# A change to a kernel

A Trainium2 kernel in raw Bass. Each change is traced through the code before it is run; then its result is given, and at the end why.

## The inputs

From the reference program:

~~~python
kernel_name = 'mk_gnn_preln_d1_gnn_r8_870089'
_drawn_inputs = setup_inputs
def setup_inputs(seed: int=0):
    np.random.seed(seed)
    _w = jnp.asarray
    def _rec_inputs():
        import jax
        import jax.numpy as jnp
        _gk = jax.random.key(seed)
        x = -0.000202 + 1 * jax.random.normal(jax.random.fold_in(_gk, 1), (6250, 128), jnp.float32)
        src = jax.random.randint(jax.random.fold_in(_gk, 2), (200000,), 0, 6250, jnp.int32)
        dst = jnp.minimum((6250 * jax.random.uniform(jax.random.fold_in(_gk, 3), (200000,)) ** 2.0).astype(jnp.int32), 49999)
        _o = jnp.argsort(dst, stable=True)
        src = src[_o]
        dst = dst[_o]
        edge_type_30 = jax.random.randint(jax.random.fold_in(_gk, 12), (200000,), 0, 30, jnp.int32)
        return (x, src, dst, edge_type_30)
    x, src, dst, edge_type_30 = _rec_inputs()
    def _L0_gnn_setup():
        import jax, jax.numpy as jnp
        import numpy as np
        N_NODES = 6250
        N_EDGES = 75000
        D_IN = 128
        D_OUT = 128
        NUM_REL = 10
        key = jax.random.key(seed)
        k_x, k_ei, k_et, k_w, k_b = jax.random.split(key, 5)
        x = jax.random.normal(k_x, (N_NODES, D_IN), dtype=jnp.float32)
        edge_index = jax.random.randint(k_ei, (2, N_EDGES), 0, N_NODES, dtype=jnp.int64)
        edge_types = jax.random.randint(k_et, (N_EDGES,), 0, 3 * NUM_REL, dtype=jnp.int64)
        bound = 1.0 / np.sqrt(D_IN)
        W = jax.random.uniform(k_w, (3, D_IN, D_OUT), minval=-bound, maxval=bound, dtype=jnp.float32)
        b = jax.random.uniform(k_b, (3, D_OUT), minval=-bound, maxval=bound, dtype=jnp.float32)
        return {'x': x, 'edge_index': edge_index, 'edge_types': edge_types, 'W': W, 'b': b}
    _L0_gnn_all = _L0_gnn_setup()
    _L0_gnn_in = {k: v for k, v in _L0_gnn_all.items() if k in ('W', 'b')}
    del _L0_gnn_all
    return {'x': x, 'src': src, 'dst': dst, 'edge_type_30': edge_type_30, 'L0_gnn_W': _L0_gnn_in['W'], 'L0_gnn_b': _L0_gnn_in['b']}
def setup_inputs(seed=0):
    import zlib
    import numpy as np
    out = dict(_drawn_inputs(seed))
    spreads = {}
    factors = {'L0_gnn_b': 3.052}
    for name, (base, spread) in spreads.items():
        noise = np.random.default_rng([zlib.crc32(name.encode()), seed]).standard_normal(out[name].shape)
        drawn = base * np.exp(spread * noise) if base else spread * noise
        out[name] = jnp.asarray(drawn.astype(out[name].dtype))
    for name, factor in factors.items():
        out[name] = (out[name] * factor).astype(out[name].dtype)
    return out
~~~

## The kernel

This version passes the check below. Parts that the changes do not touch are left out, as marked.

~~~python
from contextlib import ExitStack
import concourse.bass as bass
from concourse import mybir
F32 = mybir.dt.float32
BF16 = mybir.dt.bfloat16
I32 = mybir.dt.int32
ALU = mybir.AluOpType
ACT = mybir.ActivationFunctionType
AX_X = mybir.AxisListType.X
# ... lines 10 to 16 stand in the diff
def kernel_body(
    nc: bass.Bass,
    x: bass.AP,
    src: bass.AP,
    dst: bass.AP,
    edge_type: bass.AP,
# ... lines 23 to 25 left out
):
    N, D = x.shape
    E = src.shape[0]
    R = W.shape[0]
    RD = R * D
    BLOCKS = -(-N // P)
    NPAD = BLOCKS * P
    LAST_ROWS = N - (BLOCKS - 1) * P
    TILES = -(-E // P)
    LAST_EDGES = E - (TILES - 1) * P
    GROUPS = TILES // GROUP
    TAIL = TILES - GROUPS * GROUP
    assert GROUPS % RING == 0 and 0 < TAIL < GROUP and D == P and EARLY < RING
    EARLY_TILES = EARLY * GROUP
    assert EARLY_TILES <= P
    ALL = BLOCKS + EARLY_TILES
    SLABS = -(-TILES // P)
    FULL_SLABS = TILES // P
# ... lines 44 to 50 stand in the diff
    SLABS_E = -(-SLABS // TPP)
    assert BLOCKS % XCH == 0
# ... lines 53 to 60 stand in the diff
        def set_of(slot):
            return SETS - 1 if slot % RING == RING - 1 else slot % RING % 2
        def rows_of(w):
            if w < BLOCKS:
                return x_sb[:, w, :]
            return msg[:, (w - BLOCKS) // GROUP, (w - BLOCKS) % GROUP, 0:D]
        def sb(name, shape, dt):
            return ctx.enter_context(nc.sbuf_tensor(name, shape, dt))
        def ps(name, shape, dt=F32):
            return ctx.enter_context(nc.psum_tensor(name, shape, dt))
        def sem(name):
            return ctx.enter_context(nc.semaphore(name))
        x_sb = sb("x_sb", [P, BLOCKS, D], F32)
# ... lines 74 to 89 left out
        src_rows = sb("src_rows", [P, SLABS, P], I32)
        dst_rows = sb("dst_rows", [P, SLABS, P], I32)
        type_rows = sb("type_rows", [P, SLABS, P], I32)
        rel_rows = sb("rel_rows", [P, SLABS, P], F32)
        row_rows = rel_rows
        first_src = sb("first_src", [P, P], F32)
        first_type = sb("first_type", [P, P], F32)
        early_idx = sb("early_idx", [P, EARLY_TILES], I32)
        over = sb("over", [P, 2, EARLY_TILES], F32)
        of_rel = sb("of_rel", [P, R, EARLY_TILES], F32)
        idx_ring = sb("idx_ring", [P, RING, GROUP], I32)
        dstf_rows = type_rows[:, :, :].bitcast(F32)
        row_idx = src_rows[:, :, :].rearrange("p s e -> p (s e)")
        dst_col = dst_rows[:, :, :].rearrange("p s e -> p (s e)").bitcast(F32)
        tile_min = sb("tile_min", [P, SLABS], F32)
        tile_max = sb("tile_max", [P, SLABS], F32)
        NG = GROUPS + 1
        PER_SLAB = P // GROUP
        assert GROUPS == FULL_SLABS * PER_SLAB + REST_TILES // GROUP
        slab_ends = sb("slab_ends", [SLABS, 2, PER_SLAB + 1], F32)
        edge_ends = sb("edge_ends", [1, 2, NG], F32)
        ends_int = sb("ends_int", [1, 2, NG], I32)
        win_ends = sb("win_ends", [1, 2, NG], I32)
        win_count = sb("win_count", [1, NG], F32)
        extras = sb("extras", [1, NG], F32)
# ... lines 115 to 120 stand in the diff
        msg = sb("msg", [P, RING, GROUP, DA], F32)
        sums = sb("sums", [P, BLOCKS, DA], F32)
        deg = sb("deg", [P, BLOCKS], F32)
        rdeg = sb("rdeg", [P, BLOCKS], F32)
# ... lines 125 to 131 stand in the diff
        first_landed = sem("first_landed")
        first_made = sem("first_made")
        first_turned = sem("first_turned")
        early_idx_made = sem("early_idx_made")
        over_made = sem("over_made")
        of_rel_made = sem("of_rel_made")
        early_landed = [sem(f"early_landed{e}") for e in range(EARLY)]
        early_part = sem("early_part")
        early_added = sem("early_added")
        early_chosen = sem("early_chosen")
        iota_seeded = sem("iota_seeded")
        rows_landed = sem("rows_landed")
        dst_landed = sem("dst_landed")
# ... lines 145 to 147 left out
        iota_made = sem("iota_made")
        rows_made = sem("rows_made")
        rows_turned = sem("rows_turned")
        rows_copied = sem("rows_copied")
        b_steps = sem("b_steps")
        ends_made = sem("ends_made")
# ... lines 154 to 164 left out
        edges_turned = sem("edges_turned")
        edges_copied = sem("edges_copied")
        ends_turned = sem("ends_turned")
        ends_reduced = sem("ends_reduced")
        ends_landed = sem("ends_landed")
        plan_steps = sem("plan_steps")
        plan_made = sem("plan_made")
        ones_set = sem("ones_set")
        sums_zeroed = sem("sums_zeroed")
        gathered = [sem(f"gathered{i}") for i in range(RING)]
        tail_gathered = sem("tail_gathered")
        groups_begun = sem("groups_begun")
        idx_copied = sem("idx_copied")
        slots_free = sem("slots_free")
        first_added = sem("first_added")
        extra_added = sem("extra_added")
        onehot_made = sem("onehot_made")
        first_summed = sem("first_summed")
        extra_made = sem("extra_made")
        extra_summed = sem("extra_summed")
        rdeg_made = sem("rdeg_made")
        mean_made = sem("mean_made")
        mean_scaled = sem("mean_scaled")
        result_made = sem("result_made")
# ... lines 189 to 194 left out
        def edge_loads(eng, sb_rows, dram, s0, twice, landed):
            eng.dma_start(sb_rows[:, s0:FULL_SLABS, :],
                          dram[s0 * P * P:FULL_SLABS * P * P].rearrange("(s p e) -> p s e", p=P, e=P)).then_inc(landed, 16)
            rest = FULL_SLABS * P * P
            eng.dma_start(sb_rows[0:REST_TILES, FULL_SLABS, :],
                          dram[rest:rest + REST_TILES * P].rearrange("(p e) -> p e", e=P)).then_inc(landed, 16)
            last = dram[E - LAST_EDGES:E].rearrange("(a e) -> a e", a=1)
            eng.dma_start(sb_rows[REST_TILES:REST_TILES + 1, FULL_SLABS, 0:LAST_EDGES], last).then_inc(landed, 16)
            if twice:
                eng.dma_start(sb_rows[REST_TILES:REST_TILES + 1, FULL_SLABS, LAST_EDGES:2 * LAST_EDGES],
                              last).then_inc(landed, 16)
        assert 2 * LAST_EDGES == P
        @block.sync
        def _(sp):
            for rows, dram in ((src_rows, src), (type_rows, edge_type)):
                sp.dma_start(rows[:, 0, :], dram[0:P * P].rearrange("(p e) -> p e", e=P)).then_inc(first_landed, 16)
            for c in range(CH):
                w0, w1 = CHUNKS[c]
                if c < CH - 1:
                    sp.dma_start(x_sb[:, w0:w1, :], x_blocks[:, w0:w1, :]).then_inc(x_landed[c], 16)
                else:
                    sp.dma_start(x_sb[:, w0:w1 - 1, :], x_blocks[:, w0:w1 - 1, :]).then_inc(x_landed[c], 16)
                    sp.dma_start(x_sb[0:LAST_ROWS, w1 - 1, :], x[N - LAST_ROWS:N, :]).then_inc(x_landed[c], 16)
# ... lines 218 to 227 left out
            sp.wait_ge(ends_reduced, 4)
            for m in range(2):
                n = FULL_SLABS * PER_SLAB
                sp.dma_start(edge_ends[0:1, m, 0:n], slab_ends[0:FULL_SLABS, m, 0:PER_SLAB]).then_inc(ends_landed, 16)
                sp.dma_start(edge_ends[0:1, m, n:GROUPS],
                             slab_ends[FULL_SLABS:SLABS, m, 0:GROUPS - n]).then_inc(ends_landed, 16)
                sp.dma_start(edge_ends[0:1, m, GROUPS:NG],
                             slab_ends[FULL_SLABS:SLABS, m, PER_SLAB:PER_SLAB + 1]).then_inc(ends_landed, 16)
            for c in range(CH):
                sp.wait_ge(result_made, c + 1)
                w0, w1 = c * XCH, (c + 1) * XCH
                if c < CH - 1:
                    sp.dma_start(out_blocks[:, w0:w1, :], x_sb[:, w0:w1, :]).then_inc(result_stored, 16)
                else:
                    sp.dma_start(out_blocks[:, w0:w1 - 1, :], x_sb[:, w0:w1 - 1, :]).then_inc(result_stored, 16)
                    sp.dma_start(out[N - LAST_ROWS:N, :], x_sb[0:LAST_ROWS, w1 - 1, :]).then_inc(result_stored, 16)
            sp.wait_ge(result_stored, 16 * (CH + 1))
        @block.gpsimd
        def _(pool):
            pool.memset(ident[:, :], 0.0).then_inc(ident_made, 1)
# ... lines 248 to 260 stand in the diff
                    rows_of(BLOCKS + t), None, x,
                    bass.IndirectOffsetOnAxis(ap=early_idx[:, t:t + 1], axis=0)).then_inc(early_landed[t // GROUP], 16)
            def gather(slot, j, rows, landed):
                pool.indirect_dma_start(
                    msg[0:rows, slot, j, 0:D], None, table,
                    bass.IndirectOffsetOnAxis(ap=idx_ring[0:rows, slot, j:j + 1], axis=0)).then_inc(landed, 16)
            for i in range(YBUF):
                pool.wait_ge(y_stored[i], 16 * len(range(i, BLOCKS, YBUF)))
            for s in range(EARLY, RING):
                pool.wait_ge(idx_copied, s - EARLY + 1)
                for j in range(GROUP):
                    gather(s, j, P, gathered[s])
            with pool.Fori(1, GROUPS // RING) as r:
                for s in range(RING):
                    pool.wait_ge(idx_copied, r * RING + s + 1 - EARLY)
                    pool.wait_ge(slots_free, (r - 1) * RING + s + 1)
                    pool.sem_inc(groups_begun, 1)
                    for j in range(GROUP):
                        gather(s, j, P, gathered[s])
            pool.wait_ge(idx_copied, GROUPS + 1 - EARLY)
            pool.wait_ge(slots_free, GROUPS - RING + 1)
            for j in range(TAIL):
                gather(0, j, P if j < TAIL - 1 else LAST_EDGES, tail_gathered)
        @block.scalar
        def _(act):
            for i in range(3):
                act.dma_start(b3[i:i + 1, :], b.rearrange("(a g) f -> a (g f)", a=1)).then_inc(b_landed, 16)
            act.dma_start(w_sb[:, :, :], W.rearrange("g k f -> k g f")).then_inc(w_landed, 16)
            def root(c):
# ... lines 290 to 295 stand in the diff
                    if w == (w0 if c < CH else w1 - 2):
                        root(c + 1)
                if w < ALL:
                    act.wait_ge(turned, w + 1)
# ... lines 300 to 305 left out
                if 0 <= v < BLOCKS:
                    if v >= YBUF:
                        act.wait_ge(y_stored[v % YBUF], 16 * (v // YBUF))
                    act.activation(y_sb[:, v % YBUF, :], ps_y[v % 2][:, :], ACT.Copy).then_inc(y_copied, 1)
                if v >= BLOCKS:
# ... lines 311 to 321 stand in the diff
                        act.activation(idx_ring[:, s, :], row_idx[:, s * GROUP:(s + 1) * GROUP],
                                       ACT.Copy).then_inc(idx_copied, 1)
            with act.Fori(1, GROUPS // RING) as r:
                for s in range(RING):
                    act.wait_ge(slots_free, (r - 1) * RING + s + 1)
                    act.activation(idx_ring[:, s, :], row_idx[:, bass.ds((r * RING + s) * GROUP, GROUP)],
# ... lines 328 to 343 stand in the diff
                        last = pe.transpose(ps_e[k % 2][:, i * P:(i + 1) * P], rows[:, k * TPP + i, :], ident[:, :])
                    last.then_inc(turned_sem, 1)
            def turn_ends():
                pe.wait_ge(edges_copied, SLABS_E)
                for m, ends in enumerate((tile_min, tile_max)):
                    pe.transpose(ps_e[m][0:SLABS, 0:P], ends[:, :], ident[:, :]).then_inc(ends_turned, 1)
# ... lines 350 to 355 stand in the diff
                    pe.wait_ge(centred, w + 1)
                    if w >= 2:
                        pe.wait_ge(relu_made, w - 1)
                    pe.transpose(ps_t[w % 2][:, :], normed[:, w % NBUF, :], ident[:, :]).then_inc(turned, 1)
                if w >= 1:
# ... lines 361 to 365 left out
                    if v >= BLOCKS + 2:
                        pe.wait_ge(early_chosen, v - 1 - BLOCKS)
                    pe.matmul(ps_y[v % 2][:, :], ones3[:, :], b_split[:, :], start=True, stop=False)
                    pe.wait_ge(relu_made, v + 1)
                    pe.matmul(ps_y[v % 2][:, :], hT[:, v % 2, :], w_sb[:, :, :].rearrange("k g f -> k (g f)"),
                              start=False, stop=True).then_inc(projected, 1)
                if w == ROWS_AT * XCH:
# ... lines 373 to 408 stand in the diff
                for s in range(RING):
                    sum_windows(r * RING + s, s, gathered[s], (r if s < EARLY else r + 1) * (16 * GROUP), GROUP, P)
            sum_windows(GROUPS, 0, tail_gathered, 16 * TAIL, TAIL, LAST_EDGES)
        @block.vector
        def _(dve):
            dve.memset(sums[:, 0:HALF, :], 0.0).then_inc(sums_zeroed, 1)
            dve.wait_ge(first_landed, 32)
            dve.tensor_copy(first_src[:, :], src_rows[:, 0, :]).then_inc(first_made, 1)
            dve.tensor_copy(first_type[:, :], type_rows[:, 0, :]).then_inc(first_made, 1)
            dve.wait_ge(first_turned, 1)
            dve.tensor_copy(early_idx[:, :], ps_e[0][:, 0:EARLY_TILES]).then_inc(early_idx_made, 1)
            dve.wait_ge(first_turned, 2)
            for i in range(2):
                dve.tensor_scalar(over[:, i, :], ps_e[1][:, 0:EARLY_TILES], float((i + 1) * REL_EDGE), None,
                                  ALU.is_ge).then_inc(over_made, 1)
            dve.wait_ge(over_made, 2)
            dve.tensor_scalar(of_rel[:, 0, :], over[:, 0, :], -1.0, 1.0, ALU.mult, ALU.add).then_inc(of_rel_made, 1)
            dve.tensor_tensor(of_rel[:, 1, :], over[:, 0, :], over[:, 1, :], ALU.subtract).then_inc(of_rel_made, 1)
            dve.tensor_copy(of_rel[:, 2, :], over[:, 1, :]).then_inc(of_rel_made, 1)
            dve.memset(ones3[:, :], 1.0).then_inc(b_steps, 1)
            def bias_rows():
                dve.wait_ge(b_landed, 48)
                dve.wait_ge(ident_made, 2)
                dve.tensor_copy(b_part[:, 0, :], b3[:, :]).then_inc(b_steps, 1)
                dve.wait_ge(b_steps, 2)
                dve.tensor_tensor(b_rest[:, :], b3[:, :], b_part[:, 0, :], ALU.subtract).then_inc(b_steps, 1)
                dve.wait_ge(b_steps, 3)
                dve.tensor_copy(b_part[:, 1, :], b_rest[:, :]).then_inc(b_steps, 1)
                dve.wait_ge(b_steps, 4)
                dve.tensor_tensor(b_part[:, 2, :], b_rest[:, :], b_part[:, 1, :], ALU.subtract).then_inc(b_steps, 1)
                dve.wait_ge(b_steps, 5)
                dve.tensor_scalar(b_sum[:, :], b_part[:, 0, :], ident[0:3, 0:1], None, ALU.mult).then_inc(b_steps, 1)
                for i in (1, 2):
                    dve.wait_ge(b_steps, 5 + i)
                    dve.scalar_tensor_tensor(out=b_sum[:, :], in0=b_part[:, i, :], scalar=ident[0:3, i:i + 1],
                                             in1=b_sum[:, :], op0=ALU.mult, op1=ALU.add).then_inc(b_steps, 1)
                dve.wait_ge(b_steps, 8)
                dve.tensor_copy(b_split[:, :], b_sum[:, :]).then_inc(b_steps, 1)
            def row_stats(w):
                dve.bn_stats(stats[:, w, :], rows_of(w)).then_inc(stats_made, 1)
            def variances(c):
                w0, w1 = CHUNKS[c]
                dve.wait_ge(stats_made, w1)
                for w in range(w0, w1):
                    dve.bn_aggr(mv[:, w, :], stats[:, w, :]).then_inc(mv_made, 1)
                dve.wait_ge(mv_made, w1)
                dve.tensor_scalar(var_eps[:, w0:w1], mv[:, w0:w1, 1], EPS, None, ALU.add).then_inc(var_made, 1)
            def rows_arrived(c):
                if c < CH:
                    dve.wait_ge(x_landed[c], 16 if c < CH - 1 else 32)
                else:
                    dve.wait_ge(early_landed[c - CH], 16 * GROUP)
            def norm_stats(c):
                rows_arrived(c)
                for w in range(*CHUNKS[c]):
                    row_stats(w)
                variances(c)
            def roots(c):
                w0, w1 = CHUNKS[c]
                dve.wait_ge(std_made, c + 1)
                dve.reciprocal(rstd[:, w0:w1], std[:, w0:w1]).then_inc(rstd_made, 1)
                dve.wait_ge(rstd_made, c + 1)
            def norm_rows(w):
                if w >= NBUF:
                    dve.wait_ge(turned, w - NBUF + 1)
                dve.tensor_scalar(normed[:, w % NBUF, :], rows_of(w), mv[:, w, 0:1], rstd[:, w:w + 1],
                                  ALU.subtract, ALU.mult).then_inc(centred, 1)
            def norm(c):
                roots(c)
                for w in range(*CHUNKS[c]):
                    norm_rows(w)
            def choose(t):
                v = BLOCKS + t
                dve.wait_ge(early_part, t + 1)
                for g in range(1, R):
                    dve.scalar_tensor_tensor(
                        out=rows_of(v), in0=ps_y[v % 2][:, g * D:(g + 1) * D], scalar=of_rel[:, g, t:t + 1],
# ... lines 486 to 513 stand in the diff
                    turned_ends = ps_e[m][0:SLABS, 0:P]
                    dve.tensor_reduce(slab_ends[:, m, 0:PER_SLAB], turned_ends.rearrange("s (g j) -> s g j", j=GROUP),
                                      AX_X, op).then_inc(ends_reduced, 1)
# ... lines 517 to 569 stand in the diff
                dve.tensor_tensor(
                    to, dst_col[:, bass.ds(g * GROUP, GROUP)].unsqueeze(2).to_broadcast([P, GROUP, P]),
                    iota[:, bass.ds(w * P, P)].unsqueeze(1).to_broadcast([P, GROUP, P]),
                    ALU.is_equal).then_inc(made, 1)
            def add(bank, w, added):
                where = sums[:, bass.ds(w, 1), :].rearrange("p a f -> p (a f)")
                dve.tensor_tensor(where, where, bank, ALU.add).then_inc(added, 1)
            def add_windows(g, slot):
                first = load_first(g)
                count = dve.value_load(plan[0:1, bass.ds(g, 1), 1:2], min_val=1, max_val=BLOCKS)
                dve.wait_ge(first_summed, g + 1)
                add(ps_first[set_of(slot)], first, first_added)
                with dve.If(count > 1):
                    before = dve.value_load(plan[0:1, bass.ds(g, 1), 2:3], min_val=0, max_val=NG * BLOCKS)
                    with dve.Fori(1, count) as i:
                        w = nc.s_assert_within(first + i, 0, BLOCKS - 1, skip_runtime_bounds_check_because=
                                               "the plan's windows end at the last one: the dst behind it are clamped")
                        one_hots(onehot_x[:, :, :], g, w, extra_made)
                        dve.wait_ge(extra_summed, before + i)
# ... lines 589 to 618 stand in the diff
    import numpy as _np
    import concourse.bacc as _bacc
    from concourse import mybir as _mybir
# ... lines 622 to 635 left out
~~~

## The check

Each version is built for the chip and then run in the instruction-level simulator with its race detector on. The run must end, and the outputs must be finite and agree with the reference within bounds. A version can fail by a data race, a semaphore race, a deadlock, NaN or inf, wrong values, a read of memory that it has not written, or a refusal by the build. The simulator fills memory that was never written with NaN and refuses most reads of bytes that still belong to an earlier tile.

## Change 1, to the kernel above

~~~diff
--- before.py
+++ after.py
@@ -10,7 +10,7 @@
 P = 128
 GROUP = 8
 RING = 13
-EARLY = 6
+EARLY = 7
 REL_EDGE = 10
 EPS = 1e-5
 YBUF = 4
@@ -44,7 +44,7 @@
     REST_TILES = TILES - FULL_SLABS * P - 1
     DA = D + 1
     NBUF = 8
-    ROWS_AT, DST_AT, ENDS_AT = 3, 5, 6
+    ROWS_AT, DST_AT, ENDS_AT = 4, 5, 6
     DVE_SHARE = 2
     TPP = 4
     XCH = 7
@@ -53,8 +53,11 @@
     CH = BLOCKS // XCH
     CHUNKS = [(c * XCH, (c + 1) * XCH) for c in range(CH)]
     CHUNKS += [(BLOCKS + e * GROUP, BLOCKS + (e + 1) * GROUP) for e in range(EARLY)]
+    FINISH_FROM = GROUPS - RING
+    FINISH_BLOCKS = (CH - 1) * XCH
     HALF = BLOCKS // 2
     LAG = 3
+    SUM_AT = LAG + 2
     table = nc.dram_tensor("node_table", (R * NPAD, D), F32, kind="Internal").ap()
     with ExitStack() as ctx:
         SETS = 3
@@ -115,6 +118,8 @@
         extras_upto = sb("extras_upto", [1, NG], F32)
         zeros1 = sb("zeros1", [1, NG], F32)
         plan = sb("plan", [1, NG, 3], I32)
+        least_window = sb("least_window", [1, 1], F32)
+        finish_early = sb("finish_early", [1, 1], I32)
         iota = sb("iota", [P, NPAD], F32)
         onehot = sb("onehot", [P, SETS, GROUP, P], F32)
         onehot_x = sb("onehot_x", [P, GROUP, P], F32)
@@ -125,7 +130,7 @@
         ps_t = [ps(f"ps_t{i}", [P, P]) for i in range(2)]
         ps_y = [ps(f"ps_y{i}", [P, RD]) for i in range(2)]
         ps_e = [ps(f"ps_e{i}", [P, TPP * P]) for i in range(2)]
-        ps_first = [bank[:, 0:DA] for bank in (ps_y[0], ps_y[1], ps_e[0])]
+        ps_first = [bank[:, 0:DA] for bank in (ps_e[0], ps_e[1], ps_y[0])]
         ps_x = ps("ps_x", [P, DA])
         x_landed = [sem(f"x_landed{c}") for c in range(CH)]
         pads_set = sem("pads_set")
@@ -248,13 +253,12 @@
             pool.wait_ge(ident_made, 1)
             pool.affine_select(out=ident[:, :], in_=ident[:, :], compare_op=ALU.not_equal, fill=1.0,
                                base=0, pattern=[[-1, P]], channel_multiplier=1).then_inc(ident_made, 1)
+            pool.iota(iota[:, 0:XCH * P], [[1, XCH * P]], base=0, channel_multiplier=0,
+                      allow_small_or_imprecise_dtypes=True).then_inc(iota_seeded, 1)
             pool.memset(x_sb[:, BLOCKS - 1, :], 0.0).then_inc(pads_set, 1)
             for rows in (src_rows, dst_rows, type_rows):
                 pool.memset(rows[:, FULL_SLABS, :], 0).then_inc(pads_set, 1)
             pool.memset(msg[:, :, :, D:DA], 1.0).then_inc(ones_set, 1)
-            pool.memset(sums[:, HALF:BLOCKS, :], 0.0).then_inc(sums_zeroed, 1)
-            pool.iota(iota[:, 0:XCH * P], [[1, XCH * P]], base=0, channel_multiplier=0,
-                      allow_small_or_imprecise_dtypes=True).then_inc(iota_seeded, 1)
             pool.wait_ge(early_idx_made, 1)
             for t in range(EARLY_TILES):
                 pool.indirect_dma_start(
@@ -290,6 +294,16 @@
                 w0, w1 = CHUNKS[c]
                 act.wait_ge(var_made, c + 1)
                 act.activation(std[:, w0:w1], var_eps[:, w0:w1], ACT.Sqrt).then_inc(std_made, 1)
+            def copy_turned(k, to, turned_sem, copied_sem):
+                if 0 <= k < SLABS_E:
+                    k0 = k * TPP * P
+                    n = min(TPP * P, SLABS * P - k0)
+                    act.wait_ge(turned_sem, k + 1)
+                    act.activation(to[:, k0:k0 + n], ps_e[k % 2][:, 0:n], ACT.Copy).then_inc(copied_sem, 1)
+            act.wait_ge(iota_seeded, 1)
+            for c in range(1, CH):
+                act.add(iota[:, c * XCH * P:(c + 1) * XCH * P], iota[:, 0:XCH * P],
+                        float(c * XCH * P)).then_inc(iota_made, 1)
             root(0)
             for w in range(ALL + 1):
                 for c, (w0, w1) in enumerate(CHUNKS[:-1]):
@@ -311,11 +325,8 @@
                     act.wait_ge(of_rel_made, R)
                     act.activation(rows_of(v), ps_y[v % 2][:, 0:D], ACT.Copy,
                                    scale=of_rel[:, 0, v - BLOCKS:v - BLOCKS + 1]).then_inc(early_part, 1)
-                if XCH <= w < 2 * XCH - 1:
-                    act.wait_ge(iota_seeded, 1)
-                    c = w - XCH + 1
-                    act.add(iota[:, c * XCH * P:(c + 1) * XCH * P], iota[:, 0:XCH * P],
-                            float(c * XCH * P)).then_inc(iota_made, 1)
+                copy_turned(w - ROWS_AT * XCH, row_idx, rows_turned, rows_copied)
+                copy_turned(w - DST_AT * XCH, dst_col, edges_turned, edges_copied)
                 if w == BLOCKS - 1:
                     act.wait_ge(rows_copied, SLABS_E)
                     for s in range(EARLY, RING):
@@ -328,16 +339,16 @@
                                    ACT.Copy).then_inc(idx_copied, 1)
             act.wait_ge(slots_free, GROUPS - RING + 1)
             act.activation(idx_ring[:, 0, 0:TAIL], row_idx[:, GROUPS * GROUP:TILES], ACT.Copy).then_inc(idx_copied, 1)
-            act.wait_ge(rdeg_made, 2)
             for c in range(CH):
+                act.wait_ge(rdeg_made, 2 if c < CH - 1 else 4)
                 for w in range(c * XCH + DVE_SHARE, (c + 1) * XCH):
                     last = act.activation(sums[:, w, 0:D], sums[:, w, 0:D], ACT.Relu, scale=rdeg[:, w:w + 1])
                 last.then_inc(mean_made, 1)
         @block.tensor
         def _(pe):
             pe.wait_ge(ident_made, 2)
-            def turn(rows, turned_sem, copied_sem):
-                for k in range(SLABS_E):
+            def turn(k, rows, turned_sem, copied_sem):
+                if 0 <= k < SLABS_E:
                     if k >= 2:
                         pe.wait_ge(copied_sem, k - 1)
                     for i in range(min(TPP, SLABS - k * TPP)):
@@ -350,6 +361,29 @@
             pe.wait_ge(first_made, 2)
             for i, rows in enumerate((first_src, first_type)):
                 pe.transpose(ps_e[i][:, 0:P], rows[:, :], ident[:, :]).then_inc(first_turned, 1)
+            def sum_tiles(to, onehots, slot, tiles, last_rows):
+                for j in range(tiles):
+                    rows = P if j < tiles - 1 else last_rows
+                    last = pe.matmul(to, onehots[0:rows, j, :], msg[0:rows, slot, j, :],
+                                     start=(j == 0), stop=(j == tiles - 1))
+                return last
+            def sum_windows(g, slot, landed, level, tiles, last_rows):
+                pe.wait_ge(onehot_made, g + 1)
+                pe.wait_ge(landed, level)
+                sum_tiles(ps_first[set_of(slot)], onehot[:, set_of(slot), :, :], slot, tiles, last_rows).then_inc(
+                    first_summed, 1)
+                count = pe.value_load(plan[0:1, bass.ds(g, 1), 1:2], min_val=1, max_val=BLOCKS)
+                with pe.If(count > 1):
+                    before = pe.value_load(plan[0:1, bass.ds(g, 1), 2:3], min_val=0, max_val=NG * BLOCKS)
+                    with pe.Fori(1, count) as i:
+                        pe.wait_ge(extra_made, before + i)
+                        sum_tiles(ps_x[:, :], onehot_x, slot, tiles, last_rows).then_inc(extra_summed, 1)
+            def sum_early(s):
+                if s == 0:
+                    pe.wait_ge(plan_made, 1)
+                    pe.wait_ge(ones_set, 1)
+                    pe.wait_ge(ends_reduced, 4)
+                sum_windows(s, s, early_chosen, (s + 1) * GROUP, GROUP, P)
             pe.wait_ge(w_landed, 16)
             for w in range(ALL + 1):
                 if w < ALL:
@@ -373,36 +407,18 @@
                     pe.wait_ge(early_idx_made, 1)
                     pe.wait_ge(over_made, 2)
                     pe.wait_ge(rows_made, 3)
-                    turn(row_rows, rows_turned, rows_copied)
+                turn(w - ROWS_AT * XCH, row_rows, rows_turned, rows_copied)
                 if w == DST_AT * XCH:
                     pe.wait_ge(rows_copied, SLABS_E)
                     pe.wait_ge(ends_made, 1)
-                    turn(dstf_rows, edges_turned, edges_copied)
+                turn(w - DST_AT * XCH, dstf_rows, edges_turned, edges_copied)
                 if w == ENDS_AT * XCH:
                     pe.wait_ge(ends_made, 3)
                     turn_ends()
-            def sum_tiles(to, onehots, slot, tiles, last_rows):
-                for j in range(tiles):
-                    rows = P if j < tiles - 1 else last_rows
-                    last = pe.matmul(to, onehots[0:rows, j, :], msg[0:rows, slot, j, :],
-                                     start=(j == 0), stop=(j == tiles - 1))
-                return last
-            def sum_windows(g, slot, landed, level, tiles, last_rows):
-                pe.wait_ge(onehot_made, g + 1)
-                pe.wait_ge(landed, level)
-                sum_tiles(ps_first[set_of(slot)], onehot[:, set_of(slot), :, :], slot, tiles, last_rows).then_inc(
-                    first_summed, 1)
-                count = pe.value_load(plan[0:1, bass.ds(g, 1), 1:2], min_val=1, max_val=BLOCKS)
-                with pe.If(count > 1):
-                    before = pe.value_load(plan[0:1, bass.ds(g, 1), 2:3], min_val=0, max_val=NG * BLOCKS)
-                    with pe.Fori(1, count) as i:
-                        pe.wait_ge(extra_made, before + i)
-                        sum_tiles(ps_x[:, :], onehot_x, slot, tiles, last_rows).then_inc(extra_summed, 1)
-            pe.wait_ge(plan_made, 1)
-            pe.wait_ge(ones_set, 1)
-            pe.wait_ge(early_chosen, EARLY_TILES)
-            for s in range(EARLY):
-                sum_windows(s, s, early_chosen, (s + 1) * GROUP, GROUP, P)
+                e, j = divmod(w - BLOCKS - LAG, GROUP)
+                if j == 0 and 1 <= e < EARLY:
+                    sum_early(e - 1)
+            sum_early(EARLY - 1)
             for s in range(EARLY, RING):
                 sum_windows(s, s, gathered[s], 16 * GROUP, GROUP, P)
             with pe.Fori(1, GROUPS // RING) as r:
@@ -486,28 +502,27 @@
                         in1=rows_of(v), op0=ALU.mult, op1=ALU.add).then_inc(early_added if g < R - 1 else early_chosen, 1)
                     if g < R - 1:
                         dve.wait_ge(early_added, (R - 2) * t + g)
-            def edge_rows():
-                dve.wait_ge(rows_landed, 16 * 6)
-                dve.tensor_scalar(rel_rows[:, :, :], type_rows[:, :, :], float(2 * REL_EDGE), None,
-                                  ALU.is_ge).then_inc(rows_made, 1)
-                dve.wait_ge(rows_made, 1)
-                dve.scalar_tensor_tensor(out=rel_rows[:, :, :], in0=type_rows[:, :, :], scalar=float(REL_EDGE),
-                                         in1=rel_rows[:, :, :], op0=ALU.is_ge, op1=ALU.add).then_inc(rows_made, 1)
-                dve.wait_ge(rows_made, 2)
-                dve.scalar_tensor_tensor(out=row_rows[:, :, :], in0=rel_rows[:, :, :], scalar=float(NPAD),
-                                         in1=src_rows[:, :, :], op0=ALU.mult, op1=ALU.add).then_inc(rows_made, 1)
-            def copy_turned(to, turned_sem, copied_sem):
-                for k in range(SLABS_E):
-                    k0 = k * TPP * P
-                    n = min(TPP * P, SLABS * P - k0)
-                    dve.wait_ge(turned_sem, k + 1)
-                    dve.tensor_copy(to[:, k0:k0 + n], ps_e[k % 2][:, 0:n]).then_inc(copied_sem, 1)
-            def tile_ends():
-                dve.wait_ge(dst_landed, 16 * 4)
-                dve.tensor_copy(dstf_rows[:, :, :], dst_rows[:, :, :]).then_inc(ends_made, 1)
-                dve.wait_ge(ends_made, 1)
-                dve.tensor_reduce(tile_min[:, :], dstf_rows[:, :, :], AX_X, ALU.min).then_inc(ends_made, 1)
-                dve.tensor_reduce(tile_max[:, :], dstf_rows[:, :, :], AX_X, ALU.max).then_inc(ends_made, 1)
+            def edge_rows(step):
+                if step == 0:
+                    dve.wait_ge(rows_landed, 16 * 6)
+                    dve.tensor_scalar(rel_rows[:, :, :], type_rows[:, :, :], float(2 * REL_EDGE), None,
+                                      ALU.is_ge).then_inc(rows_made, 1)
+                if step == 1:
+                    dve.wait_ge(rows_made, 1)
+                    dve.scalar_tensor_tensor(out=rel_rows[:, :, :], in0=type_rows[:, :, :], scalar=float(REL_EDGE),
+                                             in1=rel_rows[:, :, :], op0=ALU.is_ge, op1=ALU.add).then_inc(rows_made, 1)
+                if step == 2:
+                    dve.wait_ge(rows_made, 2)
+                    dve.scalar_tensor_tensor(out=row_rows[:, :, :], in0=rel_rows[:, :, :], scalar=float(NPAD),
+                                             in1=src_rows[:, :, :], op0=ALU.mult, op1=ALU.add).then_inc(rows_made, 1)
+            def tile_ends(step):
+                if step == 0:
+                    dve.wait_ge(dst_landed, 16 * 4)
+                    dve.tensor_copy(dstf_rows[:, :, :], dst_rows[:, :, :]).then_inc(ends_made, 1)
+                    dve.wait_ge(ends_made, 1)
+                    dve.tensor_reduce(tile_min[:, :], dstf_rows[:, :, :], AX_X, ALU.min).then_inc(ends_made, 1)
+                if step == 1:
+                    dve.tensor_reduce(tile_max[:, :], dstf_rows[:, :, :], AX_X, ALU.max).then_inc(ends_made, 1)
             def group_ends():
                 for m, op in enumerate((ALU.min, ALU.max)):
                     dve.wait_ge(ends_turned, m + 1)
@@ -517,53 +532,25 @@
                     t0 = REST_TILES + 1 - TAIL
                     dve.tensor_reduce(slab_ends[:, m, PER_SLAB:PER_SLAB + 1], turned_ends[:, t0:t0 + TAIL],
                                       AX_X, op).then_inc(ends_reduced, 1)
-            bias_rows()
-            norm_stats(0)
-            for c in range(CH):
-                norm_stats(c + 1)
-                norm(c)
-                if c == ROWS_AT - 1:
-                    edge_rows()
-                if c == ROWS_AT:
-                    copy_turned(row_idx, rows_turned, rows_copied)
-                if c == DST_AT - 1:
-                    tile_ends()
-                if c == DST_AT:
-                    copy_turned(dst_col, edges_turned, edges_copied)
-                if c == ENDS_AT:
-                    group_ends()
-            for c in range(CH, CH + EARLY):
-                roots(c)
-                if c + 1 < CH + EARLY:
-                    rows_arrived(c + 1)
-                for j, w in enumerate(range(*CHUNKS[c])):
-                    norm_rows(w)
-                    if c + 1 < CH + EARLY:
-                        if j < GROUP // 2:
-                            row_stats(CHUNKS[c + 1][0] + 2 * j)
-                            row_stats(CHUNKS[c + 1][0] + 2 * j + 1)
-                        if j == GROUP // 2:
-                            variances(c + 1)
-                    if w - BLOCKS >= LAG:
-                        choose(w - BLOCKS - LAG)
-            for t in range(EARLY_TILES - LAG, EARLY_TILES):
-                choose(t)
+            plan_count = [0]
             def step(ins):
                 plan_count[0] += 1
                 ins.then_inc(plan_steps, 1)
                 dve.wait_ge(plan_steps, plan_count[0])
-            plan_count = [0]
-            dve.wait_ge(ends_landed, 6 * 16)
-            step(dve.tensor_scalar(ends_int[:, :, :], edge_ends[:, :, :], 0.0, float(N - 1), ALU.max, ALU.min))
-            step(dve.tensor_scalar(win_ends[:, :, :], ends_int[:, :, :], P.bit_length() - 1, None,
-                                   ALU.logical_shift_right))
-            step(dve.tensor_tensor(extras[:, :], win_ends[:, 1, :], win_ends[:, 0, :], ALU.subtract))
-            step(dve.memset(zeros1[:, :], 0.0))
-            step(dve.tensor_tensor_scan(extras_upto[:, :], extras[:, :], zeros1[:, :], 0.0, ALU.add, ALU.add))
-            step(dve.tensor_copy(plan[:, :, 0], win_ends[:, 0, :]))
-            step(dve.tensor_scalar(plan[:, :, 1], extras[:, :], 1.0, None, ALU.add))
-            step(dve.tensor_tensor(plan[:, :, 2], extras_upto[:, :], extras[:, :], ALU.subtract))
-            dve.sem_inc(plan_made, 1)
+            def make_plan():
+                dve.wait_ge(ends_landed, 6 * 16)
+                step(dve.tensor_scalar(ends_int[:, :, :], edge_ends[:, :, :], 0.0, float(N - 1), ALU.max, ALU.min))
+                step(dve.tensor_scalar(win_ends[:, :, :], ends_int[:, :, :], P.bit_length() - 1, None,
+                                       ALU.logical_shift_right))
+                step(dve.tensor_tensor(extras[:, :], win_ends[:, 1, :], win_ends[:, 0, :], ALU.subtract))
+                step(dve.memset(zeros1[:, :], 0.0))
+                step(dve.tensor_tensor_scan(extras_upto[:, :], extras[:, :], zeros1[:, :], 0.0, ALU.add, ALU.add))
+                step(dve.tensor_copy(plan[:, :, 0], win_ends[:, 0, :]))
+                step(dve.tensor_scalar(plan[:, :, 1], extras[:, :], 1.0, None, ALU.add))
+                step(dve.tensor_tensor(plan[:, :, 2], extras_upto[:, :], extras[:, :], ALU.subtract))
+                step(dve.tensor_reduce(least_window[:, :], win_ends[:, 0, FINISH_FROM:NG], AX_X, ALU.min))
+                step(dve.tensor_scalar(finish_early[:, :], least_window[:, :], float(FINISH_BLOCKS), None, ALU.is_ge))
+                dve.sem_inc(plan_made, 1)
             def load_first(g):
                 return dve.value_load(plan[0:1, bass.ds(g, 1), 0:1], min_val=0, max_val=BLOCKS - 1)
             def one_hots(to, g, w, made):
@@ -589,30 +576,84 @@
                         dve.wait_ge(first_added, g + 1)
                         add(ps_x[:, :], w, extra_added)
                         dve.wait_ge(extra_added, before + i)
-            dve.wait_ge(iota_made, CH - 1)
-            dve.wait_ge(sums_zeroed, 2)
-            one_hots(onehot[:, set_of(0), :, :], 0, load_first(0), onehot_made)
-            with dve.Fori(0, GROUPS // RING) as r:
+            def free_slot(g):
+                dve.wait_ge(first_added, g + 1)
+                dve.sem_inc(slots_free, 1)
+            def ring_step(g, s):
+                one_hots(onehot[:, set_of(s + 1), :, :], g + 1, load_first(g + 1), onehot_made)
+                add_windows(g, s)
+                free_slot(g)
+            def divide(c0, c1, steps):
+                b0, b1 = c0 * XCH, c1 * XCH
+                dve.tensor_scalar(deg[:, b0:b1], sums[:, b0:b1, D], 1.0, None, ALU.max).then_inc(rdeg_made, 1)
+                dve.wait_ge(rdeg_made, steps + 1)
+                dve.reciprocal(rdeg[:, b0:b1], deg[:, b0:b1]).then_inc(rdeg_made, 1)
+                dve.wait_ge(rdeg_made, steps + 2)
+                for c in range(c0, c1):
+                    w0, w1 = c * XCH, (c + 1) * XCH
+                    for w in range(w0, w0 + DVE_SHARE):
+                        dve.tensor_scalar(sums[:, w, 0:D], sums[:, w, 0:D], rdeg[:, w:w + 1], 0.0,
+                                          ALU.mult, ALU.max).then_inc(mean_scaled, 1)
+                    dve.wait_ge(mean_scaled, (c + 1) * DVE_SHARE)
+                    dve.wait_ge(mean_made, c + 1)
+                    dve.tensor_tensor(x_sb[:, w0:w1, :], sums[:, w0:w1, 0:D],
+                                      x_sb[:, w0:w1, :], ALU.add).then_inc(result_made, 1)
+            bias_rows()
+            norm_stats(0)
+            for c in range(CH):
+                if c == CH - 1:
+                    dve.memset(sums[:, HALF:BLOCKS, :], 0.0).then_inc(sums_zeroed, 1)
+                if c > 0:
+                    norm_stats(c + 1)
+                norm(c)
+                if c == 0:
+                    norm_stats(1)
+                if 0 <= c + 3 - ROWS_AT < 3:
+                    edge_rows(c + 3 - ROWS_AT)
+                if 0 <= c + 1 - DST_AT < 2:
+                    tile_ends(c + 1 - DST_AT)
+                if c == CH - 1:
+                    group_ends()
+            for c in range(CH, CH + EARLY):
+                s = c - CH - 1
+                roots(c)
+                if s >= 0:
+                    if s == 0:
+                        dve.wait_ge(iota_made, CH - 1)
+                        dve.wait_ge(sums_zeroed, 2)
+                    one_hots(onehot[:, set_of(s), :, :], s, load_first(s), onehot_made)
+                for j, w in enumerate(range(*CHUNKS[c])):
+                    norm_rows(w)
+                    if w - BLOCKS >= LAG:
+                        choose(w - BLOCKS - LAG)
+                    if j == SUM_AT:
+                        if c + 1 < CH + EARLY:
+                            norm_stats(c + 1)
+                        if s < 0:
+                            make_plan()
+                        else:
+                            add_windows(s, s)
+                            free_slot(s)
+            for t in range(EARLY_TILES - LAG, EARLY_TILES):
+                choose(t)
+            one_hots(onehot[:, set_of(EARLY - 1), :, :], EARLY - 1, load_first(EARLY - 1), onehot_made)
+            for s in range(EARLY - 1, RING):
+                ring_step(s, s)
+            with dve.Fori(1, GROUPS // RING - 1) as r:
                 for s in range(RING):
-                    one_hots(onehot[:, set_of(s + 1), :, :], r * RING + s + 1, load_first(r * RING + s + 1), onehot_made)
-                    add_windows(r * RING + s, s)
-                    dve.wait_ge(first_added, r * RING + s + 1)
-                    dve.sem_inc(slots_free, 1)
+                    ring_step(r * RING + s, s)
+            early = dve.value_load(finish_early[0:1, 0:1], min_val=0, max_val=1)
+            with dve.If(early > 0):
+                divide(0, CH - 1, 0)
+            with dve.Fori(GROUPS // RING - 1, GROUPS // RING) as r:
+                for s in range(RING):
+                    ring_step(r * RING + s, s)
             add_windows(GROUPS, 0)
             dve.wait_ge(first_added, NG)
-            dve.tensor_scalar(deg[:, :], sums[:, :, D], 1.0, None, ALU.max).then_inc(rdeg_made, 1)
-            dve.wait_ge(rdeg_made, 1)
-            dve.reciprocal(rdeg[:, :], deg[:, :]).then_inc(rdeg_made, 1)
-            dve.wait_ge(rdeg_made, 2)
-            for c in range(CH):
-                w0, w1 = c * XCH, (c + 1) * XCH
-                for w in range(w0, w0 + DVE_SHARE):
-                    dve.tensor_scalar(sums[:, w, 0:D], sums[:, w, 0:D], rdeg[:, w:w + 1], 0.0,
-                                      ALU.mult, ALU.max).then_inc(mean_scaled, 1)
-                dve.wait_ge(mean_scaled, (c + 1) * DVE_SHARE)
-                dve.wait_ge(mean_made, c + 1)
-                dve.tensor_tensor(x_sb[:, w0:w1, :], sums[:, w0:w1, 0:D],
-                                  x_sb[:, w0:w1, :], ALU.add).then_inc(result_made, 1)
+            late = dve.value_load(finish_early[0:1, 0:1], min_val=0, max_val=1)
+            with dve.If(late < 1):
+                divide(0, CH - 1, 0)
+            divide(CH - 1, CH, 2)
 _INS = ['x', 'src', 'dst', 'edge_type_30', 'L0_gnn_W', 'L0_gnn_b']
 _OUTS = [((6250, 128), 'float32')]
 def kernel(**inputs):
~~~

### Trace

1. The hunks in order.
- Constants: `EARLY` 6→7, `ROWS_AT` 3→4. New `FINISH_FROM`, `FINISH_BLOCKS`, `SUM_AT`.
- Buffers: new `least_window` and `finish_early`, each one 4-byte word. `ps_first` becomes `ps_e[0]`, `ps_e[1]`, `ps_y[0]`.
- Pool: the iota seed moves earlier, and the upper `sums` memset leaves.
- Scalar: the iota adds go to the front. `copy_turned` moves here from the Vector engine. The final loop waits for `rdeg_made` 2, and for 4 on the last chunk.
- Tensor: `turn` does one k per w, and `sum_early` is interleaved with the projections.
- Vector: `edge_rows`, `tile_ends`, `norm_stats` and the plan are restaged. Early groups are added inside the early chunks. `divide` can run before the last ring round.

2. Numbers. N=6250 gives BLOCKS=49 and NPAD=6272. E=200000 gives TILES=1563, LAST_EDGES=64, GROUPS=195, TAIL=3, so GROUPS//RING=15. SLABS=13, SLABS_E=4, REST_TILES=26, CH=7. EARLY_TILES=56 is at most 128, and ALL=105. FINISH_FROM=182, FINISH_BLOCKS=42, SUM_AT=5. Per-partition growth is a few hundred bytes, and the large printed tensors come to roughly 170 to 190 KiB against about 208 KiB usable.

3. Could the restaged transposes overwrite live data? `row_rows` is finished by Vector at c=1, 2, 3, and Tensor waits `rows_made` 3 at w=28. It turns k=0..3 at w=28..31, and Scalar copies them at the same w. `row_idx` aliases `src_rows`, whose last Vector reader precedes `rows_made` 3. At w=35 Tensor waits `rows_copied` 4 and `ends_made` 1, and at w=42 `ends_made` 3 and `edges_copied` 4. `tile_ends` writes the `type_rows` bytes at c=4, after `rows_made` 2 retired their readers. Within each `turn` sequence, `ps_e` reuse at k=2 and 3 is covered by `pe.wait_ge(copied_sem, k - 1)`. Scalar may read and write these operands. No hazard here.

4. Does the opening order cycle? `norm(0)` now precedes `norm_stats(1)`. Scalar's `root(0)` needs only `var_made` 1, and `norm_rows(0..6)` has no `turned` wait because NBUF=8. Scalar's `root(1)` then gets `var_made` 2. Both `sums` memsets are on Vector, and `dve.wait_ge(sums_zeroed, 2)` precedes the adds. `iota_made` still reaches 6, and its seed is waited for through `iota_seeded`.

5. Does `sum_early` lock with `choose`? Tensor calls it at w=60, 68, ..., 100 and once after the loop. At w=60 Tensor projects v=59, needing `early_chosen` 9, which is `choose(8)`, issued by Vector after `norm_rows(60)`. Vector reaches `add_windows(0, 0)` at w=62, after `choose(10)`, which needs `early_part` 11, hence v=59. Tensor issued that projection before `sum_early(0)`. `norm_stats(9)` precedes the add, so Scalar's `root(9)` at w=63 is fed. The last interleaved case is alike: at w=102 `choose(50)` needs v=99, projected at w=100 before `sum_early(5)`. These trips all move.

6. Do the new banks collide? Slots 0..11 alternate `ps_e[0]` and `ps_e[1]`, and slot 12 uses `ps_y[0]`. `pe.wait_ge(ends_reduced, 4)` retires the last earlier readers of `ps_e`. `ps_y[0]` is first summed at g=12, after `sum_early(6)` waited `early_chosen` 56. A set's next sum needs its `onehot_made`, issued after `free_slot` of its previous user had waited on `first_added`. This satisfies the bank rule in the Trainium skill's page "PSUM — Partial Sum Buffer".

7. Is the plan's new part initialised? `win_ends[:, 0, FINISH_FROM:NG]` is 14 values written by an earlier `step`. The reduce gives `least_window`, then `is_ge` 42 gives `finish_early`, each waited for by `plan_steps`. So `value_load` reads written data.

8. Which value does the branch take? The dst are sorted values of 6250·u². Group 182 starts at edge 182·8·128=186368, quantile 0.93184, so dst is about 0.8683·6250≈5427. Window 42 starts at 5376. One standard deviation of that order statistic is about 6 to 7 nodes, so the margin of 51 is wide. Later groups are higher. `finish_early` is therefore 1 for practically any seed, and `with dve.If(early > 0): divide(0, CH - 1, 0)` is entered.

9. How many slots are free at that point? Vector frees g=0..5 in chunks 8..13 (6), then g=6..12 (7). `dve.Fori(1, GROUPS // RING - 1)` runs r=1..13, 13·13=169 more, the last being g=13·13+12=181. The total is 6+7+169=182, so `slots_free` stands at 182 when `divide` starts. That the upper bound is exclusive follows from the following `Fori(14, 15)` and from the tail being group 195.

10. Can `divide` finish? It raises `rdeg_made` to 2, scales blocks 0 and 1, then for c=0 executes `dve.wait_ge(mean_made, c + 1)`. Only Scalar's final loop increments `mean_made`. Where is Scalar? Its ring loop at r=14, s=12 waits `slots_free` ≥ 13·13+12+1=182, which is met. The next line is `act.wait_ge(slots_free, GROUPS - RING + 1)`, that is 195−13+1=183, ahead of the tail index copy and the `for c in range(CH)` mean loop.

11. Who can bring the 183rd increment? `slots_free` is raised only by `free_slot` on Vector, and number 183 belongs to g=182 in `dve.Fori(GROUPS // RING - 1, GROUPS // RING)`. That stands after `divide(0, CH - 1, 0)` in Vector's own stream. Vector waits for `mean_made` 1, Scalar waits for `slots_free` 183, and neither can move. Tensor may sum group 182, since `one_hots` for it was issued, but that raises `first_summed`, which frees nothing. Pool waits `slots_free` 183 for the tail as well. Sync waits `result_made` 1.

12. Does the numeric side of the early finish matter? Adds from g≥182 touch windows ≥42 only, so blocks 0..41 are complete and dividing them early would be sound. The increments also agree: `rdeg_made` 2 then 4, with `steps` 0 and 2. The fault is purely the order of waits and increments on Scalar and Vector. The left-out Sync lines cannot help, because the two waits depend only on printed increments.

13. Weighing. The early interleaving, the bank moves and the aliases all close. The cycle of steps 9 to 11 is met on every schedule once `finish_early` is 1, which this input makes nearly sure. It sits in a runtime branch, and the simulator rather than the build should be what stops. The forecast is a hang near the end of round 13, with Vector inside `divide` and Scalar one slot short.

Verdict before the run: it deadlocks (chance of passing: 3 in 100).

### Result

The version deadlocked.

~~~text
DeadlockException: Deadlock detected!
simulate(): machine quiescent with 20 timeline(s) still parked — deadlock:
  core 0 I-179: parked on SemWait { wait: SyncWait { sync_type: semaphore, id: 185, ant_name: Some("result_made"), wait_mode: sem_ge_imm, wait_value: Some(1), wait_reg: None }, receive_overhead_ns: 0 }
  core 0 I-1811: parked on SemWait { wait: SyncWait { sync_type: semaphore, id: 175, ant_name: Some("slots_free"), wait_mode: sem_ge_imm, wait_value: Some(183), wait_reg: None }, receive_overhead_ns: 8 }
  core 0 I-3363: parked on SemWait { wait: SyncWait { sync_type: semaphore, id: 178, ant_name: Some("onehot_made"), wait_mode: sem_ge_reg, wait_value: None, wait_reg: Some("PE_tmp_3359") }, receive_overhead_ns: 12 }
[cut]
~~~

## Trying a fix

Steps 10 and 11 found it. Parked are Scalar (or Pool) on `slots_free` 183 and Sync on `result_made` 1; Tensor's `onehot_made` value is unprinted. Freeing group 182 before `divide` supplies the increment. Delaying Scalar's tail copy instead would lock the late branch.

~~~diff
--- before.py
+++ after.py
@@ -643,9 +643,10 @@
                 for s in range(RING):
                     ring_step(r * RING + s, s)
+            ring_step(FINISH_FROM, 0)
             early = dve.value_load(finish_early[0:1, 0:1], min_val=0, max_val=1)
             with dve.If(early > 0):
                 divide(0, CH - 1, 0)
             with dve.Fori(GROUPS // RING - 1, GROUPS // RING) as r:
-                for s in range(RING):
+                for s in range(1, RING):
                     ring_step(r * RING + s, s)
             add_windows(GROUPS, 0)
~~~

Group 182 has slot 0, so the peeled step raises `slots_free` to 183 before `divide`. Scalar then copies the tail indices and reaches the means. The last round keeps groups 183 to 194, so every count stays the same. Groups from 182 on touch only windows 42 and up when the early branch runs, apart from the divided blocks. The remaining risk is a race in the finish, which the first run never completed. Chance of passing: 88 in 100.

The patched version passed the check.

The run confirms that freeing group 182 first lets the finish complete; the patched version was not run on a chip. The patch cures the fault. The early `divide` now also waits for group 182. A later point in the last round would do too. "Scalar (or Pool)" is false for Pool, which in the failing run was held at `idx_copied` 189, with 188 given.

## Why change 1 failed

The rule comes from the code: two streams lock when each waits for an increment queued behind the other's wait. In the earlier passing kernel the same Scalar wait was harmless, because Vector divided only after `add_windows(GROUPS, 0)`, when Scalar had long been given the slot it wanted. A chip would hang too whenever `finish_early` is 1.

The trace in hindsight. The forecast was right. Steps 9 to 11 decided it. The message shows the wanted level unmet but does not print how many slots had been freed. The hang fits the branch being taken, as step 8 estimated, and the pass of the patched version bears out that one slot was missing.

Step 11 is false in one place: "Pool waits `slots_free` 183 for the tail as well". Pool first meets `pool.wait_ge(idx_copied, GROUPS + 1 - EARLY)`, which is 189. Scalar has given 6 + 14·13 = 188, the 189th being the tail copy behind its own wait, so Pool parks on `idx_copied`. The cycle does not depend on this.

The early interleaving and bank moves that steps 3 to 6 closed stand unchanged in the patched version.

To carry over. When a block that waits for another engine is moved ahead of a loop, count the increments that loop still owes, and check every wait the other engine must pass before it can answer.
